# A change to a kernel

A Trainium2 kernel in raw Bass. Each change is traced through the code before it is run; then its result is given, and at the end why.

## The inputs

The reference program's inputs, by name, type and shape:

~~~text
L0_attn_a_hidden_states: float32 [2, 1024, 256]
L0_attn_a_Wq: float32 [256, 256]
L0_attn_a_bq: float32 [256]
L0_attn_a_Wk: float32 [256, 256]
L0_attn_a_bk: float32 [256]
L0_attn_a_Wv: float32 [256, 256]
L0_attn_a_bv: float32 [256]
L0_attn_a_Wo: float32 [256, 256]
L0_attn_a_bo: float32 [256]
L0_attn_b_wq: float32 [256, 256]
L0_attn_b_wk: float32 [256, 64]
L0_attn_b_wv: float32 [256, 64]
L0_attn_b_wo: float32 [256, 256]
L0_ffn_w_gate: float32 [256, 1024]
L0_ffn_w_up: float32 [256, 1024]
L0_ffn_w_down: float32 [1024, 256]
~~~

## The kernel

This version passes the check below. Parts that the changes do not touch are left out, as marked.

~~~python
from contextlib import ExitStack
import concourse.bass as bass
from concourse import mybir
F32 = mybir.dt.float32
BF16 = mybir.dt.bfloat16
ALU = mybir.AluOpType
ACT = mybir.ActivationFunctionType
AX = mybir.AxisListType
P = 128
BATCH, SEQ, D = 2, 1024, 256
TOKENS = BATCH * SEQ
TILES = TOKENS // P
BT = SEQ // P
DK = D // P
HEADS, HD = 32, 8
# ... lines 16 to 18 left out
SCALE = 1.0 / float(HD) ** 0.5
EPS = 1e-5
INNER = 1024
BANK = 512
HALF = SEQ // BANK
GH = 4
GPB = HEADS // GH
GROUPS = BATCH * GPB
PARTS = 3
BLOCKS = 6
RUNS = ((0, 3), (3, 2), (5, 1))
ROWS = HD * BLOCKS
PAR = 64
UNITS = HALF * BT
CHUNKS = GH * BT
CPH = CHUNKS // HALF
LAG = 2
PRING = 4
BAND_AT = 7 * P
AREA = 23552
TWO_ONES = (1.0019378662109375, -1.0058441162109375)
VW = 32
def masked_blocks(unit):
    qh, kt = divmod(unit, BT)
# ... lines 43 to 45 left out
    qh, r = divmod(c, CPH)
    head, qt = divmod(r, BT // HALF)
    return qh, head, qt
SLOTS = GH * UNITS + HALF
S_BANKS = (0, 1, 7)
def slot_of(u, head, ahead=True):
    return 1 + GH * u + head + (u > LAG) + (u > BT + LAG and ahead)
def turn_slot(g, qh):
    if qh:
        return GH * (LAG + 1) + 1
    return 0 if isinstance(g, int) and g == 0 else GH * (BT + LAG + 1) + 2 - SLOTS
MASKED_UNITS = [u for u in range(UNITS) if masked_blocks(u)]
MPG = len(MASKED_UNITS)
def hybrid_kernel(nc, x_in, wq_a, bq_a, wk_a, bk_a, wv_a, bv_a, wo_a, bo_a,
                  wq_b, wk_b, wv_b, wo_b, w_gate, w_up, w_down, out):
    ctx = ExitStack()
    with ctx:
        def sb(name, shape, dt=F32):
            return ctx.enter_context(nc.sbuf_tensor(name, shape, dt))
        def sem(name):
            return ctx.enter_context(nc.semaphore(name))
# ... lines 67 to 94 left out
        bo_rows = sb("bo_rows", [P, D])
        band = sb("band", [P, 15 * P])
        vsb = sb("vsb", [P, GROUPS, BT, GH * HD])
        mneg = sb("mneg", [P, HALF, CPH])
        mres1 = sb("mres1", [P, HALF, CPH])
# ... lines 100 to 105 stand in the diff
        area = sb("area", [P, AREA])
        def carve(at, shape, dt):
            n = 1
            for size in shape:
                n *= size
            end = at + n * (4 if dt == F32 else 2) // 4
            assert end <= AREA, end
            v = area[:, at:end]
            if dt != F32:
                v = v.bitcast(dt)
            names = "abcd"[:len(shape)]
            return v.rearrange("p (" + " ".join(names) + ") -> p " + " ".join(names),
                               **dict(zip(names, shape))), end
        probs, at = carve(0, [PRING, GH, BANK], F32)
        ctx_sb, at = carve(at, [HALF, BANK], F32)
        k_max, at = carve(at, [2, GH, BANK], BF16)
        k_st_at = at
        k_st, at = carve(at, [2, GH // 2, SEQ], BF16)
        vaug_at = at
        vaug, at = carve(at, [2, BT, GH, VW], F32)
        q_st_at = at
        q_st, at = carve(at, [2, GH // 2, SEQ], BF16)
        at = q_st_at + GH * SEQ
        q_max_at = at
        q_max, at = carve(at, [2, GH, SEQ], BF16)
        q_max_end = at
        hid, at = carve(0, [2, INNER // P, BANK], F32)
        gated, at = carve(at, [2, BANK], F32)
        mag, at = carve(at, [4, BANK], F32)
        wins, at = carve(at, [6, BANK], BF16)
        tally, at = carve(at, [4, BANK], BF16)
        tally2, at = carve(at, [4, BANK], BF16)
        assert at <= q_st_at
# ... lines 139 to 146 stand in the diff
        ctxn, at = carve(q_max_at, [2, DK, BANK], F32)
        inv, at = carve(at, [2, DK, BANK], F32)
        assert at <= q_max_end
        psum = ctx.enter_context(nc.psum_tensor("psum", [P, 8, BANK], F32))
        PV_BANK = 6
        x_loaded = [sem(f"x_loaded{b}") for b in range(BATCH)]
# ... lines 153 to 159 stand in the diff
        mrow_loaded = sem("mrow_loaded")
        ctx_stored = sem("ctx_stored")
        sums_loaded = sem("sums_loaded")
        inv_stored = sem("inv_stored")
        ctx_loaded = [sem(f"ctx_loaded{i}") for i in range(2)]
        out_stored = sem("out_stored")
        const_ready = sem("const_ready")
        const_step, ones_set, vaug_set = sem("const_step"), sem("ones_set"), sem("vaug_set")
        ln_stats, ln_mv, ln_sd, ln_rstd, ln_xn = (sem(s) for s in ("ln_stats", "ln_mv", "ln_sd", "ln_rstd", "ln_xn"))
        ln_tr, ln_evac = sem("ln_tr"), sem("ln_evac")
        proj_ready, hi_done, rest_done, mid_done, lo_done = (
            sem(s) for s in ("proj_ready", "hi_done", "rest_done", "mid_done", "lo_done"))
        v_ready, v_done = sem("v_ready"), sem("v_done")
        vaug_ready = sem("vaug_ready")
        max_ready, max_used = sem("max_ready"), sem("max_used")
        split_done, mparts_ready = sem("split_done"), sem("mparts_ready")
        mT_ready, slot_used = sem("mT_ready"), sem("slot_used")
        st_ready, masked, pv_done, ctx_copied = (
            sem(s) for s in ("st_ready", "masked", "pv_done", "ctx_copied"))
        isums_ready, ctxn_ready, o_ready = sem("isums_ready"), sem("ctxn_ready"), sem("o_ready")
        mask_started, max_started = sem("mask_started"), sem("max_started")
        x_biased, x_attended, x_fed = sem("x_biased"), sem("x_attended"), sem("x_fed")
        gate_ready, up_ready, silu_done, hid_done, mag_done, wins_done, tally_done, tally2_done, sparse_done, down_ready = (
            sem(s) for s in ("gate_ready", "up_ready", "silu_done", "hid_done", "mag_done", "wins_done",
                             "tally_done", "tally2_done", "sparse_done", "down_ready"))
        QUARTERS = [
            [(0, 0, P), (1, 0, P), (0, 1, P), (1, 1, P)],
            [(0, 0, P), (1, 0, KV_HEADS * HD), (0, 1, P)],
        ]
        PCH = [2 * len(q) for q in QUARTERS]
# ... lines 190 to 206 stand in the diff
            return STACK_DMAS // 2 * (G - buf) + STACK_DMAS
        block = ctx.enter_context(nc.Block())
        @block.sync
        def _(sp):
# ... lines 211 to 227 left out
            def store_stacks(a, b):
                for j, (w, m, rows) in enumerate(QUARTERS[a]):
# ... lines 230 to 232 left out
                    for q_part, (blk, many) in enumerate(RUNS):
# ... lines 234 to 237 left out
                        to = slice(blk, blk + many)
                        if a == 1 and w == 1:
                            dst = k_stacks_b[b * GPB:(b + 1) * GPB, :, to, :].rearrange("g d k t -> (g d) k t")
                        else:
                            stacks = ((q_stacks, k_stacks), (q_stacks_b, None))[a][w]
                            dst = stacks[g0:g0 + P // HD // GH, :, :, to, :].rearrange("g h d k t -> (g h d) k t")
                        sp.dma_start(dst, src).then_inc(stacks_stored[SLOT[n]], 16)
                    if b == 0 and j == 1:
# ... lines 246 to 252 stand in the diff
            def load_max_rows(a, g, buf):
                for row_half in range(2):
                    lo = PAR * row_half
                    qs = (q_stacks, q_stacks_b)[a]
                    sp.dma_start(q_max[lo:lo + ROWS, buf, :, :],
                                 qs[g].rearrange("a d k t -> (d k) a t")).then_inc(max_loaded[buf], 16)
                    keys = slice(row_half * BANK, (row_half + 1) * BANK)
                    if a == 0:
                        sp.dma_start(k_max[lo:lo + ROWS, buf, :, :],
# ... lines 262 to 268 stand in the diff
                for par in range(2):
                    lo = PAR * par
                    qs = (q_stacks, q_stacks_b)[a]
                    sp.dma_start(q_st[lo:lo + ROWS, buf, :, :],
# ... lines 273 to 279 left out
            def load_max_stack(a, g, buf):
                if not isinstance(g, int) or g >= 2 or a:
                    sp.wait_ge(max_ready, CHUNKS * (GROUPS * a + g - 1))
                load_max_rows(a, g, buf)
            def load_st_stack(a, g, buf):
                if not isinstance(g, int) or g >= 2 or a:
                    sp.wait_ge(st_ready, GH * UNITS * (GROUPS * a + g - 1))
                load_st_rows(a, g, buf)
            def move_max(a, g, buf, qh):
                n = HALF * (GROUPS * a + g) + qh
                sp.wait_ge(slot_used, SLOTS * (GROUPS * a + g) + turn_slot(g, qh) + 1)
                if not isinstance(g, int) or n >= 4:
                    sp.wait_ge(mrow_loaded, 32 * (n - 3))
                sp.dma_start(max_rows[buf, qh].rearrange("a c (i t) -> (a c i) t", t=P),
                             mT[:, qh, :]).then_inc(mrow_stored, 16)
                sp.wait_ge(mrow_stored, 16 * (n + 1))
                for par in range(2):
                    lo = PAR * par + ROWS
                    sp.dma_start(q_st[lo:lo + PARTS, buf, :, qh * BANK:(qh + 1) * BANK],
                                 max_rows[buf, qh, par].rearrange("c (i t) -> c i t", i=GH // 2)
                                 ).then_inc(mrow_loaded, 16)
            def store_ctx(a, g, qh):
                sp.wait_ge(ctx_copied, HALF * (GROUPS * a + g) + qh + 1)
                sp.dma_start(ctx_rows[a][g, :, :, qh * BANK:(qh + 1) * BANK], ctx_sb[:, qh, :]).then_inc(ctx_stored, 16)
            def group(a, g, buf, first=False, ahead=2):
# ... lines 305 to 308 left out
                if not first:
                    store_ctx(a, g - 1, 1)
                move_max(a, g, buf, 1)
# ... lines 312 to 321 stand in the diff
                                 "g i (s c) -> g i s c", c=2 * P)).then_inc(sums_loaded, 16)
                sp.wait_ge(isums_ready, BATCH * a + b + 1)
                sp.dma_start(inv_rows[a][b].rearrange("h (s c) -> h s c", c=2 * P),
                             isums[:, b, :]).then_inc(inv_stored, 16)
                sp.wait_ge(inv_stored, 16 * (BATCH * a + b + 1))
            def load_ctx(a, b):
                for c in (HALF * b, HALF * b + 1):
                    qh = c % HALF
                    if c >= 2:
                        sp.wait_ge(o_ready, 8 * a + 2 * (c - 1))
                    for m in range(DK):
                        g0 = b * GPB + m * (GPB // DK)
                        hs = HEADS // DK
                        sp.dma_start(ctxn[:, c % 2, m, :],
                                     ctx_rows[a][g0:g0 + GPB // DK, :, 0:HD, qh * BANK:(qh + 1) * BANK]
                                     ).then_inc(ctx_loaded[c % 2], 16)
                        sp.dma_start(inv[:, c % 2, m, :],
                                     inv_rows[a][b, m * hs:(m + 1) * hs, qh * BANK:(qh + 1) * BANK].rearrange(
                                         "h (o t) -> h o t", o=1).to_broadcast((hs, HD, BANK))
# ... lines 341 to 357 stand in the diff
                    group(a, 2 * i + 2, 0)
                sp.wait_ge(ctx_stored, 16 * (HALF * (GROUPS * a + GPB) + 1))
# ... lines 360 to 365 left out
                sp.wait_ge(max_ready, CHUNKS * GROUPS * (a + 1))
# ... lines 367 to 379 left out
        def _(pe):
            def norm_transpose(k, b):
                n = 2 * k + b
                for tp in range(BT // 2):
                    pe.wait_ge(ln_xn, BT * n + 2 * tp + 2)
                    if 4 * n + tp >= 2:
                        pe.wait_ge(ln_evac, 4 * n + tp - 1)
                    for t in range(2):
                        for d in range(DK):
                            mm = pe.transpose(psum[:, 6 + tp % 2, (t * DK + d) * P:(t * DK + d + 1) * P],
                                              xn[:, 2 * tp + t, d * P:(d + 1) * P], ident[:])
                    mm.then_inc(ln_tr, 1)
            def project_half(a, b, i):
                j, half = divmod(i, HALF)
                w, m, rows = QUARTERS[a][j]
                n = PBASE[a] + b * PCH[a] + i
                if i == 0:
# ... lines 397 to 404 stand in the diff
                    mm = pe.matmul(psum[0:rows, proj_bank(a, b, i), :], w_a[a][w][:, k, m * P:m * P + rows],
                                   xnT[:, k, b * SEQ + half * BANK:b * SEQ + (half + 1) * BANK],
                                   start=(k == 0), stop=(k == DK - 1))
# ... lines 408 to 414 stand in the diff
                if n >= 2:
                    pe.wait_ge(v_done, n - 1)
                for t in range(per):
                    tok = b * SEQ + (v * per + t) * P
                    for k in range(DK):
                        mm = pe.matmul(psum[:, V_BANKS[a][b][v % 2], t * width:(t + 1) * width], xnT[:, k, tok:tok + P],
                                       w_a[a][2][:, k, :], start=(k == 0), stop=(k == DK - 1))
                mm.then_inc(v_ready, 1)
            def project(a, b):
                for i in range(PCH[a]):
                    project_half(a, b, i)
                for v in range(VCH[a]):
                    project_v(a, b, v)
            def max_scores(a, g, buf, c):
                qh, head, qt = chunk_of(c)
                tile, n = qh * (BT // HALF) + qt, CHUNKS * (GROUPS * a + g) + c
# ... lines 431 to 442 stand in the diff
                pe.wait_ge(mparts_ready, n + 1)
# ... lines 444 to 450 stand in the diff
                qh, kt = divmod(u, BT)
                slot = SLOTS * (GROUPS * a + g) + slot_of(u, head, ahead)
                if head == 0 and u == 0:
                    pe.wait_ge(st_loaded[buf], loads(GROUPS * a + g, buf))
                if head == 0 and kt == 0:
                    pe.wait_ge(mrow_loaded, 32 * (HALF * (GROUPS * a + g) + qh + 1))
                if slot >= len(S_BANKS):
                    pe.wait_ge(slot_used, slot - len(S_BANKS) + 1)
                lo = PAR * (head % 2)
# ... lines 460 to 505 left out
            def project_tile(a, tile):
                c, t = divmod(tile, 4)
                pair = t // 2
                if t == 0:
                    pe.wait_ge(ctxn_ready, 4 * a + c + 1)
                if c == 3 and t % 2 == 0:
                    pe.wait_ge(x_attended, 8 * a + 4 + pair + 1)
                for m in range(DK):
                    mm = pe.matmul(psum[:, O_BANKS[c][pair], t % 2 * D:(t % 2 + 1) * D],
                                   ctxn[:, c % 2, m, t * P:(t + 1) * P], w_a[a][3][:, m, :],
                                   start=(m == 0), stop=(m == DK - 1))
                if t % 2:
                    mm.then_inc(o_ready, 1)
# ... lines 519 to 527 stand in the diff
                    cols = slice(h * 4 * P + r, (h + 1) * 4 * P, 4)
                    for w, base, done in ((wg, 0, gate_ready), (wu, 2, up_ready)):
                        if n >= 2:
                            pe.wait_ge(hid_done, n - 1)
                        for k in range(DK):
# ... lines 533 to 567 stand in the diff
                    group(a, 2 * i + 2, 0)
                group(a, GROUPS - 1, 1, ahead=False)
# ... lines 570 to 579 left out
            for a in range(2):
# ... lines 581 to 588 left out
                gate_up(a, 1, 0)
                project_out(a, 3)
                down(a, 0)
                gate_up(a, 1, 1)
                norm_transpose(2 * a + 1, 1)
# ... lines 594 to 610 stand in the diff
                n = 2 * k + b
                act.wait_ge(ln_mv, n + 1)
                if n == 0:
                    act.wait_ge(const_ready, 1)
                act.activation(std[:], mv[:, :, 1], ACT.Sqrt, bias=eps[:]).then_inc(ln_sd, 1)
            def copy_transposed(k, b):
                n = 2 * k + b
                for tp in range(BT // 2):
                    act.wait_ge(ln_tr, 4 * n + tp + 1)
                    act.copy(xnT[:, :, (b * BT + 2 * tp) * P:(b * BT + 2 * tp + 2) * P].rearrange(
                        "p d (t c) -> p d t c", t=2),
                        psum[:, 6 + tp % 2, :].rearrange("p (t d c) -> p d t c", t=2, d=DK)).then_inc(ln_evac, 1)
            def split(a, b):
# ... lines 624 to 644 left out
            def exps(a, g, u, ahead):
# ... lines 646 to 648 left out
                for head in range(GH):
                    act.wait_ge(st_ready, GH * (UNITS * G + u) + head + 1)
                    act.activation(probs[:, u % PRING, head, :],
                                   psum[:, S_BANKS[slot_of(u, head, ahead) % len(S_BANKS)], :], ACT.Exp,
                                   scale=SCALE).then_inc(slot_used, 1)
            def copy_turned(a, g, qh):
                n = HALF * (GROUPS * a + g) + qh
# ... lines 656 to 662 stand in the diff
                act.wait_ge(pv_done, UNITS * (GROUPS * a + g) + (qh + 1) * BT)
                if not isinstance(g, int) or n >= 2:
                    act.wait_ge(ctx_stored, 16 * (n - 1))
                act.copy(ctx_sb[:, qh, :], psum[:, PV_BANK, :]).then_inc(ctx_copied, 1)
            def group(a, g, first=False, ahead=True):
                for u in range(UNITS):
# ... lines 669 to 671 left out
                        copy_ctx(a, g, 0)
                    if u == LAG + 1:
# ... lines 674 to 679 stand in the diff
                    act.wait_ge(ctx_stored, 16 * HALF * GROUPS * (f + 1))
                for r in range(5):
                    n = 32 * f + 8 * c + 4 * h + r
                    if r < 4:
                        act.wait_ge(gate_ready, n + 1)
                        if n >= 2:
                            act.wait_ge(hid_done, n - 1)
                        act.activation(gated[:, r % 2, :], psum[:, r % 2, :], ACT.Silu).then_inc(silu_done, 1)
                    if r:
                        act.wait_ge(hid_done, n)
                        if r == 1 and 8 * f + 2 * c + h:
# ... lines 691 to 701 stand in the diff
                    group(a, 2 * i + 2)
                group(a, GROUPS - 1, ahead=False)
                copy_ctx(a, GROUPS - 1, 1)
            norm(0, 0)
# ... lines 706 to 711 left out
            for a in range(2):
# ... lines 713 to 715 left out
                silu_and_size(a, 0, 0)
                silu_and_size(a, 0, 1)
                silu_and_size(a, 1, 0)
                norm(2 * a + 1, 1)
# ... lines 720 to 739 stand in the diff
                elif k % 2:
                    dve.wait_ge(x_attended, 8 * (k // 2) + 4 * (b + 1))
                else:
                    dve.wait_ge(x_fed, 4 * (b + 1))
                if n:
                    dve.wait_ge(ln_xn, BT * n)
                for t in range(BT):
                    ins = dve.bn_stats(stats[:, t, :], x[:, b * BT + t, :])
                ins.then_inc(ln_stats, 1)
                dve.wait_ge(ln_stats, n + 1)
# ... lines 750 to 755 stand in the diff
                for t in range(BT):
                    if n and t % 2 == 0:
# ... lines 758 to 763 stand in the diff
                if a == 0:
                    dve.tensor_tensor(
                        vsb[:, b * GPB:(b + 1) * GPB, 2 * v:2 * v + 2, :].rearrange("p g k c -> p k g c"),
                        bank.rearrange("p (k g c) -> p k g c", k=2, g=GPB),
                        bv_rows[:].rearrange("p (o g c) -> p o g c", o=1, g=GPB).to_broadcast((P, 2, GPB, GH * HD)),
                        ALU.add).then_inc(v_done, 1)
                else:
                    dve.tensor_copy(
                        vsb[:, b * GPB:(b + 1) * GPB, :, 0:HD].rearrange("p g k c -> p k g c"),
                        bank.rearrange("p (k g c) -> p k g c", k=BT, g=GPB)).then_inc(v_done, 1)
            def split_step(a, b, i):
                if i < PCH[a]:
                    j, half = divmod(i, HALF)
# ... lines 777 to 798 left out
            def split(a, b):
                for i in range(PCH[a] + 1):
                    split_step(a, b, i)
                for v in range(VCH[a]):
                    copy_v(a, b, v)
            def maxima(a, g, c):
                qh, head, qt = chunk_of(c)
                r = c % CPH
                G = GROUPS * a + g
                col = (head % 2) * (CPH // 2) + (head // 2) * (BT // HALF) + qt
# ... lines 809 to 815 stand in the diff
                    if not isinstance(g, int) or c >= 2 or g:
                        dve.wait_ge(max_used, CHUNKS * G + c - 1)
                    dve.sem_inc(max_started, 1)
                    at = BAND_AT - P * (qh * (BT // HALF) + qt)
                    dve.tensor_tensor_reduce(band_out[:, c % 2, :], slot, band[:, at:at + SEQ], 1.0, -3.0e38,
                                             ALU.add, ALU.max, mneg[:, qh, col:col + 1]).then_inc(max_used, 1)
# ... lines 822 to 824 left out
            def invert_sums(a, b):
                dve.wait_ge(sums_loaded, 16 * (BATCH * a + b + 1))
# ... lines 827 to 830 left out
            def add_attention(a, c):
                for pair in range(2):
                    n = 2 * c + pair
                    dve.wait_ge(o_ready, 8 * a + n + 1)
                    xs = x[:, 2 * n:2 * n + 2, :].rearrange("p t d -> p (t d)")
                    dve.tensor_tensor(xs, psum[:, O_BANKS[c][pair], :], xs, ALU.add).then_inc(x_attended, 1)
            def gated_product(f, c, h, r):
                n = 4 * (8 * f + 2 * c + h) + r
                if c >= 2 and h == 0 and r == 0:
                    dve.wait_ge(down_ready, 8 * f + 2 * (c - 1))
                dve.wait_ge(up_ready, n + 1)
# ... lines 842 to 851 stand in the diff
                for lo, w0, w1 in ((0, 0, 3), (1, 3, 5), (2, 5, 6)):
                    k = w1 - w0
                    dve.tensor_tensor(wins[:, w0:w1, :], mag[:, lo:lo + 1, :].to_broadcast((P, k, BANK)),
                                      mag[:, lo + 1:4, :], ALU.is_ge).then_inc(wins_done, 1)
# ... lines 856 to 861 stand in the diff
                                                (2, 4, ALU.add))):
# ... lines 863 to 893 stand in the diff
                    group(a, 2 * i + 2)
                invert_sums(a, 0)
# ... lines 896 to 904 left out
            for a in range(2):
# ... lines 906 to 917 left out
                hidden(a, 1, 0, begun=2)
                add_attention(a, 3)
                norm(2 * a + 1, 1)
                add_down(a, 0)
# ... lines 922 to 939 stand in the diff
            pool.wait_ge(const_step, 1)
            pool.affine_select(out=ident[:], in_=ident[:], compare_op=ALU.not_equal, fill=1.0, base=0,
# ... lines 942 to 946 left out
            def extend_v(a, g, buf):
# ... lines 948 to 955 stand in the diff
                    src = src.rearrange("p k (h d) -> p k h d", d=HD)
                else:
                    src = src.rearrange("p k (h d) -> p k h d", h=1).to_broadcast((P, BT, GH, HD))
                pool.tensor_copy(vaug[:, buf, :, :, 0:HD], src).then_inc(vaug_ready, 1)
            def split_max(a, g, qh):
                G = GROUPS * a + g
                n = HALF * G + qh
                pool.wait_ge(max_used, CHUNKS * G + CPH * (qh + 1))
                if not isinstance(g, int) or n >= 2:
                    pool.wait_ge(mT_ready, n - 1)
                def view(t):
                    return t[:, qh, :].rearrange("p (a i) -> p a i", a=2)
                s0 = 1 + 4 * n
                pool.tensor_tensor(mparts[:, qh, :, 0, :], view(mneg), view(nought), ALU.add).then_inc(split_done, 1)
                pool.wait_ge(split_done, s0 + 1)
                pool.tensor_tensor(view(mres1), view(mneg), mparts[:, qh, :, 0, :],
                                   ALU.subtract).then_inc(split_done, 1)
                pool.wait_ge(split_done, s0 + 2)
                pool.tensor_tensor(mparts[:, qh, :, 1, :], view(mres1), view(nought), ALU.add).then_inc(split_done, 1)
                pool.wait_ge(split_done, s0 + 3)
                pool.tensor_tensor(view(mres2), view(mres1), mparts[:, qh, :, 1, :],
                                   ALU.subtract).then_inc(split_done, 1)
                pool.wait_ge(split_done, s0 + 4)
                pool.tensor_tensor(mparts[:, qh, :, 2, :], view(mres2), view(nought), ALU.add).then_inc(mparts_ready, 1)
# ... lines 980 to 1001 left out
            def make_band():
# ... lines 1003 to 1007 left out
                pool.affine_select(out=band[:], in_=band[:], compare_op=ALU.is_gt, fill=0.0, base=BAND_AT,
# ... lines 1009 to 1019 stand in the diff
                    pool.tensor_tensor(x[:], x[:], bo_rows[:].rearrange("p (o d) -> p o d", o=1).to_broadcast(
                        (P, TILES, D)), ALU.add).then_inc(x_biased, 1)
# ... lines 1022 to 1049 left out
~~~

## The check

Each version is built for the chip and then run in the instruction-level simulator with its race detector on. The run must end, and the outputs must be finite and agree with the reference within bounds. A version can fail by a data race, a semaphore race, a deadlock, NaN or inf, wrong values, a read of memory that it has not written, or a refusal by the build. The simulator fills memory that was never written with NaN and refuses most reads of bytes that still belong to an earlier tile. The race detector takes semaphore waits and drains, with what follows from them, as order. Queue order serves between TensorE's matmuls and transposes, except in the row-tile case below; on another engine it does not order a compute instruction's write after an earlier compute instruction's read, whatever the distance. It also counts as data races, when nothing orders them, two engines on one PSUM bank and 32-partition quadrant, reads included; two matmuls from different row tiles of one tiling mode into one bank and quadrant; and two Pool instructions in which different Q7 cores both read or both write the same 16 partitions, the cores being counted from each operand's start partition. A wait on an engine's compute instruction covers its earlier compute instructions. Most reads of SBUF or PSUM bytes last written under another tensor's name are refused, padding included.

## Change 1, to the kernel above

~~~diff
--- before.py
+++ after.py
@@ -100,6 +100,7 @@
         mres2 = sb("mres2", [P, HALF, CPH])
         nought = sb("nought", [P, HALF, CPH])
         mparts = sb("mparts", [P, HALF, 2, PARTS, CPH // 2], BF16)
+        k_max_b = sb("k_max_b", [P, 2, BANK], BF16)
         mT = sb("mT", [CPH * PARTS, HALF, P], BF16)
         sums = sb("sums", [P, BATCH, 2 * P])
         isums = sb("isums", [P, BATCH, 2 * P])
@@ -139,8 +140,11 @@
         parts_low, at = carve(0, [4, PARTS, SEQ], BF16)
         resid_low, at = carve(at, [2, BANK], F32)
         assert at <= k_st_at
+        parts_mid, at = carve(2 * GH * BANK, [3, PARTS, SEQ], BF16)
+        assert at <= k_st_at
         parts_high, at = carve(q_st_at, [2, PARTS, SEQ], BF16)
-        parts = [parts_low[:, i] for i in range(4)] + [parts_high[:, i] for i in range(2)]
+        parts = ([parts_low[:, i] for i in range(4)] + [parts_high[:, i] for i in range(2)]
+                 + [parts_mid[:, i] for i in range(3)])
         resid_high, at = carve(at, [2, BANK], F32)
         assert at <= q_max_at
         resid = [resid_low, resid_high]
@@ -153,7 +157,7 @@
         w_loaded = [sem("wa_loaded"), sem("wb_loaded")]
         wf_loaded = sem("wf_loaded")
         bias_loaded = sem("bias_loaded")
-        stacks_stored = [sem(f"stacks_stored{i}") for i in range(6)]
+        stacks_stored = [sem(f"stacks_stored{i}") for i in range(9)]
         max_loaded = [sem(f"max_stack_loaded{i}") for i in range(2)]
         st_loaded = [sem(f"stack_loaded{i}") for i in range(2)]
         mrow_stored = sem("mrow_stored")
@@ -190,17 +194,24 @@
         PBASE = [0, BATCH * PCH[0]]
         VCH = [BT // 2, 1]
         VBASE = [0, BATCH * VCH[0]]
-        V_BANKS = [[(4, 5), (6, 7)], [(4, 4), (5, 5)]]
+        V_BANKS = [[(4, 5), (6, 7)], [(4, 4), (7, 7)]]
         def proj_bank(a, b, i):
-            return i % 2 if a == 0 and b == 1 else (PBASE[a] + b * PCH[a] + i) % 4
+            return i % 2 if b == 1 else (PBASE[a] + b * PCH[a] + i) % 4
         O_BANKS = [(2, 3), (4, 5), (6, 7), (6, 7)]
         SD = 16 * len(RUNS)
         NQ = [len(q) for q in QUARTERS]
         QBASE = [0, BATCH * NQ[0]]
         w_a = [[wqkvo[0], wqkvo[1], wqkvo[2], wqkvo[3]], [wqo_b[0], wkv_b[0], wkv_b[1], wqo_b[1]]]
         STACK_DMAS = 64
-        V_CHUNKS = (9, 11, 13, 15)
-        SLOT = [0, 1, 2, 3, 0, 1, 2, 3] + [4, 5, 4, 0, 1, 5]
+        V_CHUNKS = [(9, 11, 13, 15), (27,)]
+        P_CHUNKS = [range(0, CPH, 2), range(CPH, CPH + 12, 2)]
+        def in_feed(a, g, c):
+            return a == 1 and isinstance(g, int) and g == 0 and c < CPH
+        def max_bank(a, g, c):
+            return 6 if in_feed(a, g, c) else 2 + 2 * (c % 2)
+        def turn_bank(a, g, qh):
+            return 6 if in_feed(a, g, CPH * qh) else S_BANKS[turn_slot(g, qh) % len(S_BANKS)]
+        SLOT = [0, 1, 2, 3, 0, 1, 2, 3] + [4, 5, 4, 6, 7, 8]
         def stored(slot, pairs):
             return SD * SLOT[:pairs].count(slot)
         def loads(G, buf):
@@ -246,7 +257,7 @@
                         for i in (SLOT[n - 1], SLOT[n]):
                             sp.wait_ge(stacks_stored[i], stored(i, n + 1))
                         if a == 1:
-                            sp.wait_ge(down_ready, 8)
+                            sp.wait_ge(o_ready, 8)
                         load_max_stack(a, 0, 0)
                 if b == 0:
                     load_max_stack(a, 1, 1)
@@ -262,7 +273,7 @@
                                      k_stacks[g, :, :, :, keys].rearrange(
                                          "a d k t -> (d k) a t")).then_inc(max_loaded[buf], 16)
                     else:
-                        sp.dma_start(k_max[lo:lo + ROWS, buf, 0, :],
+                        sp.dma_start(k_max_b[lo:lo + ROWS, buf, :],
                                      k_stacks_b[g, :, :, keys].rearrange("d k t -> (d k) t")
                                      ).then_inc(max_loaded[buf], 16)
             def load_st_rows(a, g, buf):
@@ -312,10 +323,10 @@
                 store_ctx(a, g, 0)
                 if ahead >= 1:
                     move_max(a, g + 1, 1 - buf, 0)
-            def all_stored(a):
-                for i in range(6):
-                    if stored(i, QBASE[a] + BATCH * NQ[a]):
-                        sp.wait_ge(stacks_stored[i], stored(i, QBASE[a] + BATCH * NQ[a]))
+            def stored_all(a, batches):
+                n = QBASE[a] + batches * NQ[a]
+                for i in sorted(set(SLOT[QBASE[a]:n])):
+                    sp.wait_ge(stacks_stored[i], stored(i, n))
             def store_inverses(a, b):
                 sp.dma_start(sums[:, b, :],
                              ctx_rows[a][b * GPB:(b + 1) * GPB, :, HD, :].rearrange(
@@ -341,17 +352,16 @@
                                      ).then_inc(ctx_loaded[c % 2], 16)
             for a in range(2):
                 store_stacks(a, 0)
-                if a == 0:
-                    sp.wait_ge(ones_set, a + 1)
-                    load_st_stack(a, 0, 0)
+                if a == 1:
+                    stored_all(a, 1)
+                sp.wait_ge(ones_set, a + 1)
+                load_st_stack(a, 0, 0)
+                if a == 1:
+                    move_max(a, 0, 0, 0)
                 store_stacks(a, 1)
-                if a == 1:
-                    all_stored(a)
-                    sp.wait_ge(ones_set, a + 1)
-                    load_st_stack(a, 0, 0)
-                move_max(a, 0, 0, 0)
-                if a == 0:
-                    all_stored(a)
+                if a == 0:
+                    move_max(a, 0, 0, 0)
+                stored_all(a, BATCH)
                 group(a, 0, 0, first=True)
                 with sp.Fori(0, GPB // 2) as i:
                     group(a, 2 * i + 1, 1)
@@ -397,8 +407,8 @@
                     pe.wait_ge(w_loaded[a], 64)
                     pe.wait_ge(ln_evac, 4 * (4 * a + b) + 4)
                     if a == 1:
-                        pe.wait_ge(hid_done, 28 + 4 * b)
-                behind = 2 if a == 0 and b == 1 else 4
+                        pe.wait_ge(hid_done, 24 + 8 * b)
+                behind = 2 if b == 1 else 4
                 if n >= behind:
                     pe.wait_ge(rest_done, n - behind + 1)
                 for k in range(DK):
@@ -408,7 +418,7 @@
                 mm.then_inc(proj_ready, 1)
             def project_v(a, b, v):
                 if a == 1:
-                    pe.wait_ge(x_fed, 6 + 2 * b)
+                    pe.wait_ge(x_fed, 4 + 4 * b)
                 width = (D, KV_HEADS * HD)[a]
                 per = BANK // width
                 n = VBASE[a] + b * VCH[a] + v
@@ -431,12 +441,13 @@
                 if c == 0:
                     pe.wait_ge(max_loaded[buf], loads(GROUPS * a + g, buf))
                 if not isinstance(g, int) or n >= 2:
-                    pe.wait_ge(max_used, n - 1)
+                    pe.wait_ge(max_used, n if in_feed(a, g, c) else n - 1)
                 for half in (1, 0):
                     lo = PAR * half
-                    mm = pe.matmul(psum[:, 2 + 2 * (c % 2) + half, :],
+                    mm = pe.matmul(psum[:, max_bank(a, g, c) + half, :],
                                    q_max[lo:lo + ROWS, buf, head, tile * P:(tile + 1) * P],
-                                   k_max[lo:lo + ROWS, buf, 0 if a else head, :], start=True, stop=True)
+                                   k_max_b[lo:lo + ROWS, buf, :] if a else k_max[lo:lo + ROWS, buf, head, :],
+                                   start=True, stop=True)
                 mm.then_inc(max_ready, 1)
             def turn_max(a, g, qh):
                 n = HALF * (GROUPS * a + g) + qh
@@ -444,7 +455,7 @@
                 slot = SLOTS * (GROUPS * a + g) + turn_slot(g, qh)
                 if slot >= len(S_BANKS):
                     pe.wait_ge(slot_used, slot - len(S_BANKS) + 1)
-                bank = psum[:, S_BANKS[slot % len(S_BANKS)], :].bitcast(BF16)
+                bank = psum[:, turn_bank(a, g, qh), :].bitcast(BF16)
                 pe.transpose(bank[0:CPH * PARTS, 0:P], mparts[:, qh].rearrange("p a c i -> p (a c i)"),
                              ident_bf[:]).then_inc(mT_ready, 1)
             def scores(a, g, buf, u, head, ahead):
@@ -519,9 +530,9 @@
             def project_out(a, c):
                 for t in range(4):
                     project_tile(a, 4 * c + t)
-            def gate_up(f, c, h):
+            def gate_up(f, c, h, leading=()):
                 pe.wait_ge(ln_evac, 4 * (2 * (2 * f + 1) + c // HALF) + 4)
-                if f == 0 and c == 3 and h == 1:
+                if f == 0 and c == 3 and h == 0:
                     pe.wait_ge(rest_done, PBASE[1] + PCH[1])
                 for r in range(4):
                     n = 32 * f + 8 * c + 4 * h + r
@@ -533,35 +544,45 @@
                             mm = pe.matmul(psum[:, base + r % 2, :], w[:, k, cols],
                                            xnT[:, k, c * BANK:(c + 1) * BANK], start=(k == 0), stop=(k == DK - 1))
                         mm.then_inc(done, 1)
-            def down(f, c, first=0, last=INNER // P - 1):
+                    if leading:
+                        max_scores(1, 0, 0, leading[r])
+            def down(f, c, first=0, last=INNER // P - 1, leading=()):
                 half = INNER // P // 2
                 pe.wait_ge(sparse_done, 8 * f + 2 * c + last // half + 1)
-                if f == 0 and c == 3 and first == 0:
+                if f == 0 and c == 2 and first == 0:
                     pe.wait_ge(v_done, VBASE[1] + VCH[1])
                 for pair in range(2):
                     if c and first == 0:
                         pe.wait_ge(x_fed, 8 * f + 2 * (c - 1) + pair + 1)
                     for t in range(2):
                         tok = (2 * pair + t) * P
-                        to = psum[:, 4 + 2 * pair + t, 0:D] if c == 3 else psum[:, 4 + pair, t * D:(t + 1) * D]
+                        to = psum[:, 4 + pair, t * D:(t + 1) * D]
                         for i in range(first, last + 1):
                             mm = pe.matmul(to, hid[:, c % 2, i, tok:tok + P], wd[:, i, :],
-                                           start=(i == 0), stop=(i == INNER // P - 1))
-                    if last == INNER // P - 1:
-                        mm.then_inc(down_ready, 1)
+                                           start=(i == 0 and (c < 3 or t == 0)), stop=(i == INNER // P - 1),
+                                           skip_group_check=(c == 3))
+                        if t == 1 and last == INNER // P - 1:
+                            mm.then_inc(down_ready, 1)
+                        if leading:
+                            max_scores(1, 0, 0, leading[2 * pair + t])
             def attend(a):
-                pe.wait_ge(rest_done, PBASE[a] + (BATCH, 1)[a == 0] * PCH[a])
-                pe.wait_ge(v_done, VBASE[a] + (BATCH, 1)[a == 0] * VCH[a])
-                for c in range(CHUNKS):
-                    if a == 0 and c < CPH and c % 2 == 0:
-                        project_half(a, 1, c // 2)
-                    if a == 0 and c in V_CHUNKS:
-                        project_v(a, 1, V_CHUNKS.index(c))
-                    if c == CPH + 3:
-                        pe.wait_ge(rest_done, PBASE[a] + BATCH * PCH[a])
-                        pe.wait_ge(v_done, VBASE[a] + BATCH * VCH[a])
+                if a == 0:
+                    pe.wait_ge(rest_done, PCH[0])
+                    pe.wait_ge(v_done, VCH[0])
+                else:
+                    turn_max(a, 0, 0)
+                for c in range(CPH * a, CHUNKS):
+                    if c in P_CHUNKS[a]:
+                        project_half(a, 1, P_CHUNKS[a].index(c))
+                    if c in V_CHUNKS[a]:
+                        project_v(a, 1, V_CHUNKS[a].index(c))
+                    if a == 0 and c == CPH + 3:
+                        pe.wait_ge(rest_done, BATCH * PCH[a])
+                        pe.wait_ge(v_done, BATCH * VCH[a])
                         turn_max(a, 0, 0)
                     max_scores(a, 0, 0, c)
+                pe.wait_ge(rest_done, PBASE[a] + BATCH * PCH[a])
+                pe.wait_ge(v_done, VBASE[a] + BATCH * VCH[a])
                 group(a, 0, 0, first=True)
                 for i in range(0, (GROUPS - 2) // 2):
                     group(a, 2 * i + 1, 1)
@@ -594,17 +615,21 @@
                 gate_up(a, 2, 0)
                 down(a, 1)
                 gate_up(a, 2, 1)
-                gate_up(a, 3, 0)
-                down(a, 2)
                 if a == 0:
                     norm_transpose(2, 0)
                     project(1, 0)
-                gate_up(a, 3, 1)
-                down(a, 3, last=INNER // P // 2 - 1)
-                down(a, 3, first=INNER // P // 2)
-                if a == 0:
+                    gate_up(a, 3, 0)
+                    down(a, 2, leading=range(0, 4))
+                    gate_up(a, 3, 1, leading=range(4, 8))
+                    down(a, 3, last=INNER // P // 2 - 1, leading=range(8, 12))
+                    down(a, 3, first=INNER // P // 2, leading=range(12, 16))
                     norm_transpose(2, 1)
-                    project(1, 1)
+                else:
+                    gate_up(a, 3, 0)
+                    gate_up(a, 3, 1)
+                    down(a, 2)
+                    down(a, 3, last=INNER // P // 2 - 1)
+                    down(a, 3, first=INNER // P // 2)
         @block.scalar
         def _(act):
             def norm(k, b):
@@ -656,7 +681,7 @@
                 act.wait_ge(mT_ready, n + 1)
                 if not isinstance(g, int) or n >= 2:
                     act.wait_ge(mrow_stored, 16 * (n - 1))
-                bank = psum[:, S_BANKS[turn_slot(g, qh) % len(S_BANKS)], :].bitcast(BF16)
+                bank = psum[:, turn_bank(a, g, qh), :].bitcast(BF16)
                 act.copy(mT[:, qh, :], bank[0:CPH * PARTS, 0:P]).then_inc(slot_used, 1)
             def copy_ctx(a, g, qh):
                 n = HALF * (GROUPS * a + g) + qh
@@ -674,6 +699,8 @@
                         copy_turned(a, g, 1)
                     if u == BT + LAG + 1 and ahead:
                         copy_turned(a, g + 1, 0)
+                    if first and a == 1 and u == 2:
+                        stacks_out(a)
                     exps(a, g, u, ahead)
             def silu_and_size(f, c, h):
                 if c == 0 and h == 0:
@@ -691,11 +718,14 @@
                             act.wait_ge(wins_done, 3 * (8 * f + 2 * c + h))
                         act.activation(mag[:, r - 1, :], hid[:, c % 2, 4 * h + r - 1, :],
                                        ACT.Abs).then_inc(mag_done, 1)
+            def stacks_out(a):
+                n = QBASE[a] + BATCH * NQ[a]
+                for i in sorted(set(SLOT[n - NQ[a]:n])):
+                    act.wait_ge(stacks_stored[i], stored(i, n))
             def attend(a):
-                for i in range(6):
-                    if stored(i, QBASE[a] + BATCH * NQ[a]):
-                        act.wait_ge(stacks_stored[i], stored(i, QBASE[a] + BATCH * NQ[a]))
-                copy_turned(a, 0, 0)
+                if a == 0:
+                    stacks_out(a)
+                    copy_turned(a, 0, 0)
                 group(a, 0, first=True)
                 with act.Fori(0, (GROUPS - 2) // 2) as i:
                     group(a, 2 * i + 1)
@@ -720,20 +750,22 @@
                 silu_and_size(a, 1, 1)
                 copy_transposed(2 * a + 1, 1)
                 silu_and_size(a, 2, 0)
+                if a == 0:
+                    norm(2, 0)
                 silu_and_size(a, 2, 1)
-                silu_and_size(a, 3, 0)
-                if a == 0:
-                    norm(2, 0)
+                if a == 0:
                     copy_transposed(2, 0)
                     split(1, 0)
+                silu_and_size(a, 3, 0)
                 silu_and_size(a, 3, 1)
                 if a == 0:
                     norm(2, 1)
                     copy_transposed(2, 1)
+                    copy_turned(1, 0, 0)
                     split(1, 1)
         @block.vector
         def _(dve):
-            def norm(k, b):
+            def measure(k, b):
                 n = 2 * k + b
                 if k == 0:
                     dve.wait_ge(x_loaded[b], 16)
@@ -750,6 +782,8 @@
                 for t in range(BT):
                     ins = dve.bn_aggr(mv[:, t, :], stats[:, t, :])
                 ins.then_inc(ln_mv, 1)
+            def scale(k, b):
+                n = 2 * k + b
                 dve.wait_ge(ln_sd, n + 1)
                 dve.reciprocal(rstd[:], std[:]).then_inc(ln_rstd, 1)
                 dve.wait_ge(ln_rstd, n + 1)
@@ -758,6 +792,9 @@
                         dve.wait_ge(ln_tr, 4 * (n - 1) + t // 2 + 1)
                     dve.tensor_scalar(xn[:, t, :], x[:, b * BT + t, :], mv[:, t, 0:1], rstd[:, t:t + 1],
                                       ALU.subtract, ALU.mult).then_inc(ln_xn, 1)
+            def norm(k, b):
+                measure(k, b)
+                scale(k, b)
             def copy_v(a, b, v):
                 dve.wait_ge(v_ready, VBASE[a] + b * VCH[a] + v + 1)
                 bank = psum[:, V_BANKS[a][b][v % 2], :]
@@ -809,7 +846,8 @@
                 if r == 0 and (not isinstance(g, int) or G >= 1):
                     dve.wait_ge(mparts_ready, HALF * (G - 1) + qh + 1)
                 dve.wait_ge(max_ready, CHUNKS * G + c + 1)
-                slot = psum[:, 2 + 2 * (c % 2):4 + 2 * (c % 2), :].rearrange("p b c -> p (b c)")
+                bank = max_bank(a, g, c)
+                slot = psum[:, bank:bank + 2, :].rearrange("p b c -> p (b c)")
                 if a == 0:
                     dve.tensor_reduce(mneg[:, qh, col:col + 1], slot, AX.X, ALU.max, negate=True).then_inc(max_used, 1)
                 else:
@@ -842,10 +880,12 @@
                 dve.wait_ge(silu_done, n + 1)
                 dve.tensor_tensor(hid[:, c % 2, 4 * h + r, :], psum[:, 2 + r % 2, :], gated[:, r % 2, :],
                                   ALU.mult).then_inc(hid_done, 1)
-            def hidden(f, c, h, follower=None, begun=0):
+            def hidden(f, c, h, follower=None, begun=0, leading=(), between=()):
                 n0 = 8 * f + 2 * c + h
                 for r in range(begun, 4):
                     gated_product(f, c, h, r)
+                    if between:
+                        maxima(1, 0, between[r])
                 dve.wait_ge(mag_done, 4 * (n0 + 1))
                 if n0:
                     dve.wait_ge(tally2_done, 4 * n0)
@@ -856,6 +896,8 @@
                 dve.wait_ge(wins_done, 3 * (n0 + 1))
                 if follower:
                     gated_product(f, *follower, 0)
+                if leading:
+                    maxima(1, 0, leading[0])
                 if n0:
                     dve.wait_ge(sparse_done, n0)
                 for r, (i, j, op) in enumerate(((0, 1, ALU.add), (3, 4, ALU.add), (5, 1, ALU.subtract),
@@ -863,31 +905,38 @@
                     dve.tensor_tensor(tally[:, r, :], wins[:, i, :], wins[:, j, :], op).then_inc(tally_done, 1)
                 if follower:
                     gated_product(f, *follower, 1)
+                if leading:
+                    maxima(1, 0, leading[1])
                 for r, (i, op) in enumerate(((2, ALU.add), (0, ALU.subtract), (3, ALU.subtract), (5, ALU.add))):
                     dve.wait_ge(tally_done, 4 * n0 + r + 1)
                     dve.tensor_tensor(tally2[:, r, :], tally[:, r, :], wins[:, i, :], op).then_inc(tally2_done, 1)
+                if leading:
+                    maxima(1, 0, leading[2])
                 for r, (need, op) in enumerate(((2.0, ALU.is_ge), (1.0, ALU.is_ge), (0.0, ALU.is_ge),
                                                 (1.0, ALU.is_le))):
                     dve.wait_ge(tally2_done, 4 * n0 + r + 1)
                     ins = dve.scalar_tensor_tensor(out=hid[:, c % 2, 4 * h + r, :], in0=tally2[:, r, :], scalar=need,
                                                    in1=hid[:, c % 2, 4 * h + r, :], op0=op, op1=ALU.mult)
                 ins.then_inc(sparse_done, 1)
-            def add_down(f, c):
+                if leading:
+                    maxima(1, 0, leading[3])
+            def add_down(f, c, leading=()):
                 for pair in range(2):
+                    if leading:
+                        maxima(1, 0, leading[2 * pair])
                     dve.wait_ge(down_ready, 8 * f + 2 * c + pair + 1)
                     xs = x[:, 4 * c + 2 * pair:4 * c + 2 * pair + 2, :]
-                    if c == 3:
-                        down_product = psum[:, 4 + 2 * pair:6 + 2 * pair, 0:D]
-                    else:
-                        down_product = psum[:, 4 + pair, :].rearrange("p (t d) -> p t d", t=2)
-                    dve.tensor_tensor(xs, down_product, xs, ALU.add).then_inc(x_fed, 1)
+                    dve.tensor_tensor(xs, psum[:, 4 + pair, :].rearrange("p (t d) -> p t d", t=2), xs,
+                                      ALU.add).then_inc(x_fed, 1)
+                    if leading:
+                        maxima(1, 0, leading[2 * pair + 1])
             def attend(a):
-                for c in range(CHUNKS):
+                for c in range(CPH * a, CHUNKS):
                     maxima(a, 0, c)
-                    if a == 0 and c <= CPH and c % 2 == 0:
-                        split_step(a, 1, c // 2)
-                    if a == 0 and c - 1 in V_CHUNKS:
-                        copy_v(a, 1, V_CHUNKS.index(c - 1))
+                    if c in P_CHUNKS[a] or c - 2 in P_CHUNKS[a]:
+                        split_step(a, 1, (c - P_CHUNKS[a][0]) // 2)
+                    if c - 1 in V_CHUNKS[a]:
+                        copy_v(a, 1, V_CHUNKS[a].index(c - 1))
                 group(a, 0)
                 with dve.Fori(0, GPB // 2) as i:
                     group(a, 2 * i + 1)
@@ -922,18 +971,23 @@
                 hidden(a, 1, 1, follower=(2, 0))
                 hidden(a, 2, 0, begun=2)
                 add_down(a, 1)
-                hidden(a, 2, 1, follower=(3, 0))
-                hidden(a, 3, 0, begun=2)
-                if a == 0:
-                    norm(2, 0)
-                add_down(a, 2)
-                if a == 0:
+                if a == 0:
+                    measure(2, 0)
+                    gated_product(a, 2, 1, 0)
+                    scale(2, 0)
+                    hidden(a, 2, 1, begun=1)
                     split(1, 0)
-                hidden(a, 3, 1)
-                add_down(a, 3)
-                if a == 0:
+                    hidden(a, 3, 0, leading=range(0, 4))
+                    add_down(a, 2)
+                    hidden(a, 3, 1, between=range(4, 8), leading=range(8, 12))
+                    add_down(a, 3, leading=range(12, 16))
                     norm(2, 1)
-                    split(1, 1)
+                else:
+                    hidden(a, 2, 1, follower=(3, 0))
+                    hidden(a, 3, 0, begun=2, follower=(3, 1))
+                    hidden(a, 3, 1, begun=2)
+                    add_down(a, 2)
+                    add_down(a, 3)
         @block.gpsimd
         def _(pool):
             pool.memset(ident[:], 0.0).then_inc(const_step, 1)
@@ -948,8 +1002,8 @@
                 G = GROUPS * a + g
                 if not isinstance(g, int) or g >= 2:
                     pool.wait_ge(pv_done, UNITS * (G - 1))
-                if isinstance(g, int) and g == 0:
-                    pool.wait_ge(v_done, VBASE[a] + BATCH * VCH[a])
+                if isinstance(g, int) and g < 2:
+                    pool.wait_ge(v_done, VBASE[a] + (g + 1) * VCH[a])
                 pool.wait_ge(vaug_set, a + 1)
                 src = vsb[:, g, :, 0:(GH * HD, HD)[a]]
                 if a == 0:
@@ -1009,11 +1063,14 @@
                                    pattern=[[-1, 15 * P]], channel_multiplier=1).then_inc(const_step, 1)
             for a in range(2):
                 if a == 1:
-                    pool.wait_ge(down_ready, 8)
+                    pool.wait_ge(sparse_done, 8)
                 pool.memset(area[:, k_st_at:vaug_at], TWO_ONES[a]).then_inc(ones_set, 1)
                 pool.memset(area[:, vaug_at:q_st_at], 1.0).then_inc(vaug_set, 1)
+                if a == 1:
+                    split_max(a, 0, 0)
                 extend_v(a, 0, 0)
-                split_max(a, 0, 0)
+                if a == 0:
+                    split_max(a, 0, 0)
                 if a == 0:
                     pool.wait_ge(bias_loaded, 64)
                     pool.wait_ge(ln_xn, BATCH * BT)
~~~

### Trace

1. Hunks in order.
 - `k_max_b`: a new SBUF tensor of 2 KiB per partition.
 - `parts_mid`: area words 4096 to 8704, becoming part slots 6 to 8, with nine `stacks_stored` semaphores.
 - Tables: `V_BANKS`, `proj_bank`, `V_CHUNKS`, `P_CHUNKS`, `in_feed`, `max_bank`, `turn_bank`, `SLOT`.
 - SP: the load wait becomes `o_ready` 8; keys go to `k_max_b`; `stored_all`; `move_max(1, 0, 0, 0)` moves ahead of the batch 1 stores.
 - PE: `project_half` and `project_v` waits; `max_scores` bank and wait; `turn_max` bank; `gate_up` and `down` gain `leading`; `down` for c = 3 packs each pair into one bank; `attend(1)` begins with `turn_max` and chunk 16; the tail is reordered.
 - ACT: `copy_turned` bank, `stacks_out`, new order in the feed.
 - DVE: `measure`/`scale`, `leading`/`between` maxima, `add_down`.
 - Pool: `sparse_done` 8, `split_max` before `extend_v`, per-batch `v_done`.

2. `parts_mid` overlap. hid buffer 1 holds words 4096 to 8192 and gated buffer 0 holds 8192 to 8704. Slots 6 to 8 are written by `split(1, 1)`, after `proj_ready` from matmuls that PE issues after `down(0, 3)`. The Trainium skill's TensorE page says matmuls complete in program order, so that wait covers the hid reads. The gated reads precede `sparse_done` 8, which `down` waits on. These close. Which `resid` a batch uses is left out (lines 777 to 798); no verdict rests on it. The later exps rewrite probs 2 (4096 to 6144) at u = 2, and `stacks_out(a)` stands before `exps` there.

3. `k_max_b` is written by `sp.dma_start(k_max_b[lo:lo + ROWS, buf, :], ...)` and read for a = 1 after `max_loaded[buf]`, on the same 48 rows of each half. Its total space cannot be formed. The q_max load waits `o_ready` 8, the last use of ctxn by PE; inv is consumed before `ctxn_ready`, which PE waited on. Closed.

4. Does the pool memset hit live bytes? k_st and vaug cover words 11264 to 15360, where wins, tally and tally2 lie (11264 to 14848). `pool.wait_ge(sparse_done, 8)` is met by the last DVE op of hidden(0, 3, 1), which covers their readers. Closed. q_st buffer 0 (15360 to 16384) overlaps part slot 4; `stored_all(1, 1)` waits for slot 4 at 96 and slot 5 at 48 before `load_st_stack`. Closed.

5. `down` with c = 3. For pair 0, t = 0, i = 0 has start and clears bank 4's bits; t = 1, i = 0 lacks it and finds clear bits, so it overwrites columns 256 to 511. The second call (i = 4 to 7) accumulates both. That is the skill's idiom of `first_mm` only on the first matmul of a shared bank with disjoint columns. `down_ready` fires once per pair, at t = 1 of the final half. Correct.

6. Does the feed deadlock? PE: `gate_up(3, 0)`, then down(2) with chunks 0 to 3, gate_up(3, 1) with 4 to 7, down(3) halves with 8 to 11 and 12 to 15. DVE: hidden(3, 0) takes 0 to 3, add_down(2), hidden(3, 1) takes 4 to 7 between products and 8 to 11, add_down(3) takes 12 to 15. down(2) needs `sparse_done` 6, which hidden(2, 1) gave earlier. The first half of down(3) needs 7, from hidden(3, 0), and `x_fed` 5 and 6 from add_down(2). The second half needs 8, which comes before maxima 11. At pair 0, PE gives chunk 12, `down_ready`, chunk 13; DVE takes 12, the add, 13. No cycle. Chunks share banks 6 and 7, and PE waits `max_used` for n, that is, every earlier maximum.

7. Other banks: `project(1, 0)` uses banks 0 to 3 after `hid_done` 24 (c = 2 finished); V goes to bank 4 after `x_fed` 4; `gate_up(3, 0)` waits `rest_done` for batch 0; `down(2)` waits `v_done`. All hold.

8. Banks 6 and 7 around the second normalisation. PE order after chunk 15 is `norm_transpose(2, 1)`, then `attend(1)`, whose first act is `turn_max(a, 0, 0)`. norm_transpose writes `psum[:, 6 + tp % 2, ...]`: tp 0 and 2 in bank 6, tp 1 and 3 in bank 7. Its first write is after `ln_xn`, a DVE increment issued after maximum 15, so the maxima are covered.

9. Next, `turn_max(1, 0, 0)`. `in_feed(1, 0, 0)` is true, so `turn_bank` is 6; before, slot 1056 gave `S_BANKS[0]`, bank 0. The transpose writes `bank[0:CPH * PARTS, 0:P]`, partitions 0 to 47 of bank 6. Who reads bank 6 last? ACT's `copy_transposed(2, 1)` at tp = 2 reads all 128 partitions of it and increments `ln_evac`. With n = 5 that increment is number 4·5 + 3 = 23.

10. What has PE waited on by then? In norm_transpose, tp = 2 waits `ln_evac` 4·5 + 2 − 1 = 21 and tp = 3 waits 22. So only tp 0 and 1 are known to be evacuated. In turn_max the waits are `mparts_ready` 33 and `slot_used` 1056 − 3 + 1 = 1054.
 - `mparts_ready` 33 comes from the pool's `split_max(1, 0, 0)`, which waits `max_used` 512 + 16, `mT_ready` 31 and earlier pool work. All of that comes from maxima 0 to 15, before DVE's norm(2, 1), so it carries nothing of ACT's tp = 2 copy.
 - `slot_used` 1054 is reached in the last group of the first attention.
 - `ln_xn` for tp = 3 is DVE's count 8·5 + 8; DVE's `scale(2, 1)` waits only its own `ln_rstd`, `ln_tr` of n = 4 and `ln_sd`, which ACT increments before copy_transposed(2, 1).
 None reaches 23.

11. Could a later wait serve? `project_half(1, 1, 0)` does wait `ln_evac` 4·5 + 4 = 24, but it stands at c = 16 inside the loop, after `turn_max`. ACT's own order (copy_transposed, then copy_turned) orders only ACT. Lines 581 to 588, which hold the call of attend, are left out; the printed lines of `attend`, `turn_max` and `norm_transpose` have no such wait.

12. Effect: PE's transpose into bank 6 is unordered with the ACT read of bank 6 in the same quadrants. Soon after tp = 3's four transposes the turn may issue, while ACT may still be copying tp = 2. The skill's PSUM page calls an overlapping TensorE write and ScalarE read a collision; here the write can also replace transposed xn before it is copied. The detector needs only the missing order.

13. Remaining places. `move_max(1, 0, 0, 0)` waits `slot_used` 1057, which copy_turned(1, 0, 0) gives before ACT's split(1, 1); SP's batch 1 stores come after it, and nothing in that chain needs them. V for batch 1 goes to bank 7 at c = 27, after the `ln_evac` wait. `extend_v` waits `v_done` for batch 0 at g = 0, and group 0 lies in batch 0.

14. Weighing: the bank 6 write in `turn_max` against `copy_transposed(2, 1)`, tp = 2, lacks an order on every schedule. Wrong values could follow but would be met later. No deadlock or build fault was found. The forecast is a data race on PSUM bank 6 between TensorE and ScalarE.

Verdict before the run: it fails with a data race (chance of passing: 6 in 100).

### Result

The version failed with a data race.

~~~text
PsumBankConflict: PSUM bank conflict (core 0): Activation READ(psum) and the earlier PE WRITE(psum) both use PSUM bank 6, partitions 0-31, and nothing orders them: the earlier instruction is PE instruction #4637 and engine Activation is only synchronized with PE instructions through #4632.
Prior Instruction I-7977 :  PE Matmult wait:S[slot_used]>=1054 out=[dt.bfloat16@psum_set+6144:[[8192, 48], [1, 128]]] in=[dt.bfloat16@ident_bf_set:[[128, 128], [1, 128]], dt.bfloat16@mparts_set:[[96, 128], [1, 48]]] start_tensor_calc=True stop_tensor_calc=True is_transpose=True tile_size=(128, 64) tile_position=(0, 0)  update:S[mT_ready]++1
Current Instruction I-15881 : ACT TensorCopy wait:S[ln_tr]>=23 out=[dt.float32@xnT_set+1536:[[4096, 128], [2048, 2], [1, 256]]] in=[dt.float32@psum_set+3072:[[4096, 128], [128, 2], [256, 2], [1, 128]]]  update:S[ln_evac]++1
~~~

## Trying a fix

Steps 9 to 12 found it: PE #4637 is the bank 6 transpose in `turn_max(1, 0, 0)`, waiting `slot_used` 1054; I-15881, waiting `ln_tr` 23, is `copy_transposed(2, 1)` at tp = 2. The repair tried makes PE wait for `ln_evac` 23 before that turn.

~~~diff
--- before.py
+++ after.py
@@ -571,4 +571,5 @@
                     pe.wait_ge(v_done, VCH[0])
                 else:
+                    pe.wait_ge(ln_evac, 4 * (2 * BATCH + 1) + 3)
                     turn_max(a, 0, 0)
                 for c in range(CPH * a, CHUNKS):
~~~

The wait is for 4·5 + 3 = 23, given by the copy that reads bank 6 last, so the turn follows it. That copy needs only `ln_tr` 23, already issued by PE, and ACT reaches it before `copy_turned(1, 0, 0)`; no cycle arises. Bank 7 still has the wait for 24 in `project_half`. The remaining risk is a later fault that this one hid, likely in the early stack loads, in reused part slots or around left-out lines. Chance of passing: 80 in 100.

The patched version passed the check.

The run confirms that the wait for `ln_evac` 23 cures the race and that no later fault fails the check; the patched version was not run on a chip. It orders only what the fault needs and gives up only the chance that the turn overlaps the tp = 2 copy; the change stays whole. The printed lines show no second place to mend: bank 7 is next written after the wait for 24.

## Why change 1 failed

The deciding rule comes from the check and the Trainium skill's PSUM page: two engines on one bank and quadrant need an order between them. Before the change this turn used `S_BANKS[0]`, bank 0, and stood after the projections, whose `ln_evac` wait for 24 covered all four copies. A chip may be harmed: an overlap raises `PSUM_COLLISION`, and the write can replace transposed xn before it is copied (not run).

The trace in hindsight. Steps 8 to 12 decided it, and the message bears out the missing order that they name. Step 10 is wrong where it says that all that `split_max(1, 0, 0)` waits for comes from maxima 0 to 15: `mT_ready` 31 comes from a PE turn of the first attention. That turn is earlier still, so it carries nothing of the tp = 2 copy either. Step 4 is wrong in one detail: the instruction that raises `sparse_done` to 8 is not the last DVE op of `hidden(0, 3, 1)`, since maximum 11 follows it, as step 6 says; the readers of wins, tally and tally2 are still covered. The pass of the patched version bears out in the simulator the closings of steps 2 to 7 and 13 together, including the `down` for c = 3 with each pair in one bank and the feed order, though no hunk was tested alone. Step 2 left the choice of `resid` to left-out lines 777 to 798, and step 11 noted the unseen call of `attend`; the message confirms that no wait there orders the pair.

To carry over. When a write is moved to another PSUM bank or ahead of other work on its engine, find each other engine's last access to the new bank in the quadrants written, and check that an order already taken covers it: a wait on that access or on a later compute instruction or drain of the same engine, or a chain through another engine; here the ring waits reached 22 and the read was number 23.
